# A change to a kernel

A Trainium2 kernel in raw Bass. Each change is traced through the code before it is run; then its result is given, and at the end why.

## The inputs

From the reference program:

~~~python
kernel_name = 'mk_flamingo_gated_d2_seqx_r8_03a5b6'
~~~

The reference program's inputs, by name, type and shape:

~~~text
x: float32 [8, 128, 128]
ctx_1024: float32 [8, 128, 128]
g_xattn: float32 [2]
g_ffn: float32 [2]
L0_xattn_W_q: float32 [128, 128]
L0_xattn_W_k: float32 [128, 128]
L0_xattn_W_v: float32 [128, 128]
L0_xattn_W_o: float32 [128, 128]
L0_xattn_b_o: float32 [128]
L0_ffn_w_gate: float32 [512, 128]
L0_ffn_w_up: float32 [512, 128]
L0_ffn_w_down: float32 [128, 512]
L1_ffn_attn_nw: float32 [128]
L1_ffn_attn_nb: float32 [128]
L1_ffn_wg: float32 [128, 8]
L1_ffn_inter_w: float32 [8, 128, 512]
L1_ffn_inter_b: float32 [8, 512]
L1_ffn_output_w: float32 [8, 512, 128]
L1_ffn_output_b: float32 [8, 128]
L1_ffn_res_inter_w: float32 [128, 512]
L1_ffn_res_inter_b: float32 [512]
L1_ffn_res_output_w: float32 [512, 128]
L1_ffn_res_output_b: float32 [128]
L1_ffn_res_coef: float32 [128, 2]
~~~

## The kernel

This version passes the check below. Parts that the changes do not touch are left out, as marked.

~~~python
from contextlib import ExitStack
import numpy as np
import concourse.bass as bass
from concourse import mybir
F32 = mybir.dt.float32
BF16 = mybir.dt.bfloat16
I32 = mybir.dt.int32
ALU = mybir.AluOpType
ACT = mybir.ActivationFunctionType
AX = mybir.AxisListType
P = 128
NB = 8
T = NB * P
H, DK = 16, 8
HU = 4
NU = H // HU
FI = 512
NC = FI // P
E = 8
CAP = T // E
ROWS = 6 * DK
MROW = 2
SLOT = 32
EPS = 1e-5
EPS_IN = 1e-12
ROUND = 12582912.0
NEG = -1e30
QMAX = 127.0
NO_TOKEN = 4 * T
TWO_ONES = float(np.array([0x3F803F80], np.uint32).view(np.float32)[0])
GROUP_ENDS = (3, 6, 7)
GROUP_OF = [sum(e < b for e in GROUP_ENDS) for b in range(NB)]
LOAD_OF = (0, 1, 1, 1, 2, 2, 2, 2)
CHUNKS = ((0, 1), (1, 2), (2, 4), (4, 8))
CHUNK_OF = (0, 1, 2, 2, 3, 3, 3, 3)
R2_BANKS = (6, 7, 2, 3)
def gated_flamingo(nc, a):
    ctx = ExitStack()
    with ctx:
        def sb(name, shape, dt=F32):
            return ctx.enter_context(nc.sbuf_tensor(name, shape, dt))
        def sem(name):
            return ctx.enter_context(nc.semaphore(name))
        def dram(name, shape, dt):
            return nc.dram_tensor(name, shape, dt, kind="Internal").ap()
        bank = [ctx.enter_context(nc.psum_tensor(f"bank{i}", [P, 512], F32)) for i in range(8)]
        q_dram = dram("q_dram", [6, P, T], BF16)
        k_dram = dram("k_dram", [6, P, T], BF16)
        disp_dram = dram("disp_dram", [E * CAP, P + 1], F32)
        moe_dram = dram("moe_dram", [T, P], F32)
        x = sb("x", [P, NB, P])
        ctx_tok = sb("ctx_tok", [P, NB, P])
        ctx_t = sb("ctx_t", [P, T])
        w_att = sb("w_att", [P, 4, P])
        wk, wq, wv, wo = (w_att[:, n, :] for n in range(4))
        rows = sb("rows", [P, ROWS_N])
        bo, g4, rob = rows[:, 0:P], rows[:, P:P + 4], rows[:, P + 4:2 * P + 4]
        ob = rows[:, 2 * P + 4:].rearrange("p (e d) -> p e d", e=E)
# ... lines 59 to 66 left out
        ones = sb("ones", [P, P])
        ones_b = sb("ones_b", [P, P], BF16)
        before_b = sb("before_b", [P, P], BF16)
        mask_b = sb("mask_b", [P, HU, P], BF16)
        half_neg = sb("half_neg", [P, 2])
        ranks = sb("ranks", [P, E])
# ... lines 73 to 89 left out
        rest = sb("rest", [P, 2, T])
        q_st = sb("q_st", [P, 2, H // 2, T // 2], BF16)
        k_st = sb("k_st", [P, 2, H // 2, T // 2], BF16)
        v_st = sb("v_st", [P, NB, H, SLOT])
# ... lines 94 to 170 left out
        def group(b):
            ends = (-1,) + GROUP_ENDS
            return slice(ends[GROUP_OF[b]] + 1, b + 1)
        def unit_cols(u):
            return u % 2, (u // 2) * HU
        def tokens(b):
            return slice(P * b, P * b + P)
        def chunk_tokens(i):
            return slice(P * CHUNKS[i][0], P * CHUNKS[i][1])
        def at(b):
            return b // 4, slice(P * (b % 4), P * (b % 4) + P)
        def piece(c):
            return c // 2, c % 2
        def piece_bank(c):
            i, kind = piece(c)
            lo_, hi_ = CHUNKS[i]
            return bank[BANK["proj_q" if kind else "proj_k", i]][:, 0:P * (hi_ - lo_)]
# ... lines 188 to 196 left out
                def step(i):
                    tok = chunk_tokens(i)
                    for need, p, count, first, step_ in runs:
                        sp.wait_ge(s[("part_h", "part_m", "part_l")[need]], 2 * i + kind + 1)
                        src = part[:, first:first + (count if step_ else 1), kind, tok]
                        if not step_:
                            src = src.to_broadcast([P, count, tok.stop - tok.start])
                        sp.dma_start(dr[p:p + count, :, tok].rearrange("r p t -> p r t"),
                                     src).then_inc(s[f"{out_sem}{i}"], 16)
                return step
            def read(st_, dr, out_sem, runs):
                def step(i):
                    sp.wait_ge(s[f"{out_sem}{i}"], 16 * len(runs))
                    sp.wait_ge(s["k_ones"], 2 if i == 3 else 1)
                    half, first = at(CHUNKS[i][0])
                    tok = chunk_tokens(i)
                    to = slice(first.start, first.start + tok.stop - tok.start)
                    for side in range(2):
                        sp.dma_start(st_[64 * side:64 * side + ROWS, half, :, to],
                                     dr[:, :, tok].rearrange("r (d s h) t -> s (r d) h t", d=DK,
                                                             s=2)[side]
                                     ).then_inc(s[f"qk_in{i}"], 16)
# ... lines 219 to 227 left out
            def load_ffn(b):
                sp.dma_start(w_raw[:, :, :], a["w_ffn"]).then_inc(s["wffn_in"], 16)
            def load_ctx(b):
                sp.dma_start(ctx_tok[:, :, :], a["ctx_tok"]).then_inc(s["ctxtok_in"], 16)
            def load_cols(b):
                sp.dma_start(cols[:, :], a["cols"]).then_inc(s["cols_in"], 16)
                sp.dma_start(rows[:, P + 4:], a["rows"][P + 4:].partition_broadcast(P)).then_inc(
                    s["rows2_in"], 16)
            def zero_out(b):
                sp.wait_ge(s["zeros_made"], 1)
                sp.dma_start(disp_dram.rearrange("(p c) d -> p (c d)", p=P),
                             zeros[:, :]).then_inc(s["zero_out"], 16)
                sp.dma_start(moe_dram.rearrange("(p c) d -> p (c d)", p=P),
                             zeros[:, 0:T]).then_inc(s["zero_out"], 16)
            def load_res(b):
                sp.dma_start(w_res[:, :], a["w_res"]).then_inc(s["wres_in"], 16)
            def load_iw(b):
                sp.dma_start(iw[:, :, :], a["iw"]).then_inc(s["iw_in"], 16)
            def load_ow(b):
                sp.dma_start(ow[:, :, :, :], a["ow"]).then_inc(s["ow_in"], 16)
# ... lines 248 to 272 left out
        def _(g):
            steps = [0]
            def then(ins):
                steps[0] += 1
                ins.then_inc(s["pool_step"], 1)
                g.wait_ge(s["pool_step"], steps[0])
            written = {}
            def mark(key, ins):
                steps[0] += 1
                written[key] = steps[0]
                ins.then_inc(s["pool_step"], 1)
            def needs(key):
                g.wait_ge(s["pool_step"], written[key])
# ... lines 286 to 290 left out
            def k_ones1(b):
                g.memset(k_st[:, 1, :, :].rearrange("p h t -> p (h t)").bitcast(F32),
                         TWO_ONES).then_inc(s["k_ones"], 1)
            def pow0(b):
                g.wait_ge(s["ln0_var"], b + 1)
                then(g.tensor_scalar(ve0[:, b:b + 1], mv0[:, b, 1:2], EPS, None, ALU.add))
                g.tensor_tensor(rs0[:, b:b + 1], ve0[:, b:b + 1], half_neg[:, 0:1],
                                ALU.pow).then_inc(s["ln0_rstd"], 1)
# ... lines 299 to 307 left out
            def zero_v(i):
                g.memset(v_st[:, 2 * i:2 * i + 2, :, :], 0.0).then_inc(s["vst_zero"], 1)
                g.wait_ge(s["vst_zero"], i + 1)
                g.memset(v_st[:, 2 * i:2 * i + 2, :, DK], 1.0).then_inc(s["v_ones"], 1)
            def make_zeros(b):
                g.memset(zeros[:, :], 0.0).then_inc(s["zeros_made"], 1)
            def make_routing(b):
                g.wait_ge(s["ones_made"], 1)
                g.affine_select(out=before_b[:, :], in_=ones_b[:, :], compare_op=ALU.is_ge,
                                fill=0.0, base=-1, pattern=[[1, P]],
# ... lines 318 to 322 left out
            def scale_bo(b):
                g.wait_ge(s["tanh_done"], 1)
                g.tensor_scalar(bo, bo, tg[:, 0:1], None, ALU.mult).then_inc(s["bo_scaled"], 1)
            def add_bo(b):
                g.wait_ge(s["bo_scaled"], 1)
                g.wait_ge(s["ln0_done"], b + 1)
                g.tensor_tensor(x[:, b, :], x[:, b, :], bo, ALU.add).then_inc(s["bo_added"], 1)
            def max_h(b):
                g.wait_ge(s["max_done"], NU * (b + 1))
                if b >= 2:
                    g.wait_ge(s["nmt_ready"], b - 1)
                mark(("max_h", b), g.tensor_copy(nm_p[:, b % 2, :, 0, :], nmax[:, b % 2]))
            def max_m(b):
                needs(("max_h", b))
                g.tensor_tensor(nm_p[:, b % 2, :, 1, :], nmax[:, b % 2], nm_p[:, b % 2, :, 0, :],
                                ALU.subtract).then_inc(s["nm_split"], 1)
            def mask_unit(u):
                def step(b):
                    n = NU * b + u
                    g.wait_ge(s["exp_done"], n + 1)
                    g.affine_select(out=pr[:, n % 4, :, :], in_=pr[:, n % 4, :, :],
                                    compare_op=ALU.is_ge, fill=0.0, base=0,
                                    pattern=[[0, HU], [1, P]],
                                    channel_multiplier=-1).then_inc(s["masked"], 1)
                return step
            def rstd(k, var_sem):
                def step(b):
                    m, v_ = mv[:, k, b], ve[:, k, b]
                    n = 2 if k == 2 else 1
                    g.wait_ge(s[var_sem], b + 1)
                    then(g.tensor_scalar(v_[:, 0:1], m[:, 1:2], EPS, None, ALU.add))
                    if k == 2:
                        then(g.tensor_scalar(v_[:, 1:2], v_[:, 0:1], EPS_IN, m[:, 1:2], ALU.mult,
                                             ALU.add))
                    mark((k, "rstd", b), g.tensor_tensor(
                        rs[:, k, b, 0:n], v_[:, 0:n], half_neg[:, 0:n], ALU.pow))
                return step
            def shift(k, out_sem):
                def step(b):
                    n = 1 if k == 2 else 0
                    needs((k, "rstd", b))
                    g.tensor_scalar(nmr[:, k, b:b + 1], mv[:, k, b, 0:1], rs[:, k, b, n:n + 1],
                                    -1.0, ALU.mult, ALU.mult).then_inc(s[out_sem], 1)
                return step
            def scl_f(b):
                g.wait_ge(s["f_inv"], b + 1)
                g.wait_ge(s["wstep_done"], 1)
                g.tensor_scalar(fa[:, b, 3:4], w_step[:, 3:4], fa[:, b, 1:2], None,
                                ALU.mult).then_inc(s["f_scl"], 1)
                g.tensor_scalar(fa[:, b, 4:5], fa[:, b, 1:2], fa[:, b, 1:2], w_step[:, 4:5],
                                ALU.mult, ALU.mult).then_inc(s["f_scl"], 1)
            def scl_d(b):
                g.wait_ge(s["ft_ready"], b + 1)
                g.tensor_scalar(fa[:, b, 8:9], fa[:, b, 6:7], w_step[:, 5:6], None,
                                ALU.mult).then_inc(s["d_scl"], 1)
            def scatter(b):
# ... lines 379 to 383 left out
                g.indirect_dma_start(
                    out=disp_dram, out_offset=bass.IndirectOffsetOnAxis(ap=put_i[:, b:b + 1], axis=0),
                    in_=z_tok[:, b, :], in_offset=None, bounds_check=E * CAP - 1,
                    oob_is_err=False).then_inc(s["put_out"], 16)
            steps_of = {"pow0": pow0, "make_mask": make_mask, "zero_v": zero_v,
                        "k_ones1": k_ones1, "make_zeros": make_zeros,
# ... lines 390 to 400 left out
            for e in range(E):
                g.wait_ge(s["y_done"], e + 1)
                g.indirect_dma_start(
                    out=moe_dram, out_offset=bass.IndirectOffsetOnAxis(ap=tok_i[:, e:e + 1], axis=0),
                    in_=y[:, e, :], in_offset=None, bounds_check=T - 1,
                    oob_is_err=False).then_inc(s["moe_out"], 16)
        @block.scalar
        def _(act):
# ... lines 409 to 412 left out
            def hi(c):
                i, kind = piece(c)
                act.wait_ge(s["projq_ready" if kind else "projk_ready"], i + 1)
                act.copy(part[:, 0, kind, chunk_tokens(i)], piece_bank(c)).then_inc(s["part_h"], 1)
            def mid(c):
                i, kind = piece(c)
                act.wait_ge(s["rest1"], c + 1)
                act.copy(part[:, 1, kind, chunk_tokens(i)],
                         rest[:, kind, chunk_tokens(i)]).then_inc(s["part_m"], 1)
            def copy_x(i):
                act.wait_ge(s["xt_ready"], i + 1)
                tok = chunk_tokens(i)
                act.copy(xn_t[:, tok], bank[BANK["turn_x", i]][:, 0:tok.stop - tok.start]).then_inc(
                    s["xt_copied"], 1)
            def tanh_w(b):
                act.wait_ge(s["rows_in"], 16)
                act.activation(tg[:, :], g4, ACT.Tanh).then_inc(s["tanh_done"], 1)
            def copy_v(i):
                act.wait_ge(s["v_ones"], i + 1)
                act.wait_ge(s["v_ready"], i + 1)
                act.copy(v_st[:, 2 * i:2 * i + 2, :, 0:DK],
                         bank[BANK["v_proj", i]][:, 0:2 * P].rearrange(
                             "p (b h d) -> p b h d", b=2, d=DK)).then_inc(s["v_copied"], 1)
            def copy_nm(b):
                act.wait_ge(s["nmt_ready"], b + 1)
                if b >= 2:
                    act.wait_ge(s[f"m_in{b % 2}"], 32 * (b // 2))
                act.copy(nm_t[:, b % 2, :], bank[BANK["turn_max", b]][
                    0:2 * MROW * NB, 0:P // 2].bitcast(BF16)).then_inc(s["nm_copied"], 1)
            def exp_unit(u):
                def step(b):
                    n = NU * b + u
                    act.wait_ge(s["st_ready"], n + 1)
                    if n >= 4:
                        act.wait_ge(s["pv_done"], n - 3)
                    act.activation(pr[:, n % 4, :, :],
                                   bank[BANK[f"scores_t{u}", b]][:, :].rearrange(
                                       "p (j q) -> p j q", j=HU),
                                   ACT.Exp, scale=float(DK) ** -0.5).then_inc(s["exp_done"], 1)
                return step
            def copy_o(b):
                act.wait_ge(s["pv_done"], NU * (b + 1))
                if b >= 2:
                    act.wait_ge(s["ot_ready"], b - 1)
                act.copy(o_sb[:, b % 2, :], bank[BANK["values0", b]][:, :]).then_inc(
                    s["o_copied"], 1)
            def copy_ct(b):
                act.wait_ge(s["ct_ready"], b + 1)
                if b >= 2:
                    act.wait_ge(s["wo_ready"], b - 1)
                act.copy(c_t[:, b % 2, :], bank[BANK["turn_c", b]][:, 0:P]).then_inc(
                    s["ct_copied"], 1)
            def norm(k, out, rstd_sem, used_sem, out_sem):
                def step(b):
                    act.wait_ge(s[rstd_sem], b + 1)
                    if b >= 2:
                        act.wait_ge(s[used_sem], b - 1)
                    act.activation(out[:, b % 2, :], x[:, b, :], ACT.Identity,
                                   bias=nmr[:, k, b:b + 1],
                                   scale=rs[:, k, b, 0:1]).then_inc(s[out_sem], 1)
                return step
            def norm_z(b):
                act.wait_ge(s["e_rstd"], b + 1)
                act.activation(z_tok[:, b, 0:P], x[:, b, :], ACT.Identity, bias=nmr[:, 2, b:b + 1],
                               scale=rs[:, 2, b, 1:2]).then_inc(s["z_ready"], 1)
            def round_f(b):
                act.wait_ge(s["f_inv"], b + 1)
                if b >= 2:
                    act.wait_ge(s["fqt_ready"], b - 1)
                act.activation(fr[:, b % 2, :], fx[:, b % 2, :], ACT.Copy, bias=ROUND,
                               scale=fa[:, b, 2:3]).then_inc(s["round_ready"], 1)
            def copy_fq(b):
                act.wait_ge(s["fqt_ready"], b + 1)
                if b >= 2:
                    act.wait_ge(s["up_ready"], b - 1)
                act.activation(fq_t[:, b % 2, :], bank[BANK["turn_fq", b]][:, 0:P], ACT.Copy,
                               bias=-ROUND).then_inc(s["fqt_copied"], 1)
            def tanh_g(b):
                act.wait_ge(s["f_scl"], 2 * b + 1)
                act.wait_ge(s["gate_ready"], b + 1)
                if b >= 2:
                    act.wait_ge(s["gate_read"], b - 1)
                act.activation(sg[:, b % 2, :], bank[BANK["gate", b]][:, :], ACT.Tanh,
                               scale=fa[:, b, 3:4]).then_inc(s["tanh_g"], 1)
            def round_ft(b):
                act.wait_ge(s["ft_ready"], b + 1)
                if b >= 2:
                    act.wait_ge(s["ftt_ready"], b - 1)
                act.activation(ftr[:, b % 2, :], ft[:, b % 2, :], ACT.Copy, bias=ROUND,
                               scale=fa[:, b, 7:8]).then_inc(s["ftr_ready"], 1)
            def copy_ft(b):
                act.wait_ge(s["ftt_ready"], b + 1)
                if b >= 2:
                    act.wait_ge(s["down_ready"], b - 1)
                act.activation(ftq_t[:, b % 2, :, :].rearrange("p c t -> p (c t)"),
                               bank[BANK["turn_ft", b]][:, :], ACT.Copy, bias=-ROUND).then_inc(
                                   s["ftt_copied"], 1)
            def copy_ax(b):
                act.wait_ge(s["axt_ready"], b + 1)
                if b >= 2:
                    act.wait_ge(s["as_ready"], b - 1)
                act.activation(ax_t[:, b % 2, :], bank[BANK["turn_ax", b]][:, 0:P], ACT.Copy,
                               scale=float(P) ** -0.5).then_inc(s["axt_copied"], 1)
            def exp_a(b):
                act.wait_ge(s["asc_ready"], b + 1)
                if b >= 2:
                    act.wait_ge(s["pt_ready"], b - 1)
                act.activation(ap_[:, b % 2, :], bank[BANK["att_scores", b]][:, 0:P], ACT.Exp,
                               bias=am[:, b, 0:1], accum_out=am[:, b, 1:2]).then_inc(
                                   s["p_done"], 1)
            def copy_pt(b):
                act.wait_ge(s["pt_ready"], b + 1)
                if b >= 2:
                    act.wait_ge(s["av_ready"], b - 1)
                act.activation(ap_t[:, b % 2, :], bank[BANK["turn_p", b]][:, 0:P], ACT.Copy,
                               scale=tg[:, 1:2]).then_inc(s["pt_copied"], 1)
            def copy_at(b):
                act.wait_ge(s["zt_ready"], b + 1)
                if b == 0:
                    act.wait_ge(s["cols_in"], 16)
                act.activation(a_t[:, tokens(b)], bank[BANK["turn_z", b]][:, 0:P], ACT.Identity,
                               bias=nb, scale=nw).then_inc(s["at_ready"], 1)
            def copy_lg(b):
                act.wait_ge(s["lg_ready"], b + 1)
                act.copy(lg[:, b, :], bank[BANK["logits", b]][:, 0:E + 2]).then_inc(
                    s["lg_copied"], 1)
            steps_of = {"hi": hi, "mid": mid, "copy_x": copy_x, "tanh_w": tanh_w, "copy_v": copy_v,
# ... lines 540 to 565 left out
        def _(v):
            steps = [0]
            def then(ins):
                steps[0] += 1
                ins.then_inc(s["dve_step"], 1)
                v.wait_ge(s["dve_step"], steps[0])
            written = {}
            def mark(key, ins):
                steps[0] += 1
                written[key] = steps[0]
                ins.then_inc(s["dve_step"], 1)
            def needs(key):
                v.wait_ge(s["dve_step"], written[key])
            v.memset(k_st[:, 0, :, :].rearrange("p h t -> p (h t)").bitcast(F32),
                     TWO_ONES).then_inc(s["k_ones"], 1)
            v.memset(ones[:, :], 1.0).then_inc(s["ones_made"], 1)
            v.memset(ones_b[:, :], 1.0).then_inc(s["ones_made"], 1)
            def stats0(b):
                v.wait_ge(s[f"x_in{LOAD_OF[b]}"], 16)
                mark(("stats0", b), v.bn_stats(st0[:, b, :], x[:, b, :]))
            def aggr0(b):
                needs(("stats0", b))
                v.bn_aggr(mv0[:, b, :], st0[:, b, :]).then_inc(s["ln0_var"], 1)
            def norm0(b):
                v.wait_ge(s["ln0_rstd"], b + 1)
                v.tensor_scalar(xn[:, b, :], x[:, b, :], mv0[:, b, 0:1], rs0[:, b:b + 1],
                                ALU.subtract, ALU.mult).then_inc(s["ln0_done"], 1)
            def rest_of(c):
                i, kind = piece(c)
                v.wait_ge(s["part_h"], c + 1)
                v.tensor_tensor(rest[:, kind, chunk_tokens(i)], piece_bank(c),
                                part[:, 0, kind, chunk_tokens(i)], ALU.subtract).then_inc(
                                    s["rest1"], 1)
            def lo(c):
                i, kind = piece(c)
                v.wait_ge(s["part_m"], c + 1)
                v.tensor_tensor(part[:, 2, kind, chunk_tokens(i)], rest[:, kind, chunk_tokens(i)],
                                part[:, 1, kind, chunk_tokens(i)], ALU.subtract).then_inc(
                                    s["part_l"], 1)
            def w_abs(n):
                v.wait_ge(s["wffn_in"], 16)
                v.tensor_reduce(w_sum[:, n:n + 1], w_raw[:, n, :], AX.X, ALU.add,
                                apply_absolute_value=True).then_inc(s["wsum_ready"], 1)
            def tern_step(b):
                v.wait_ge(s["wsum_all"], 1)
                v.tensor_scalar(w_step[:, 0:3], bank[BANK["sum_w", 0]][:, 0:3], 1.0 / (P * FI), EPS,
                                ALU.mult, ALU.max).then_inc(s["wstep_ready"], 1)
# ... lines 613 to 619 left out
            def tern_min(n):
                needs("w_inv")
                mark(("tern_min", n), v.tensor_scalar(w_raw[:, n, :], w_raw[:, n, :],
                                                      w_inv[:, n:n + 1], 1.0, ALU.mult, ALU.min))
            def tern_max(n):
                needs(("tern_min", n))
                mark(("tern_max", n), v.tensor_scalar(w_raw[:, n, :], w_raw[:, n, :], -1.0, ROUND,
                                                      ALU.max, ALU.add))
            def tern_out(n):
                needs(("tern_max", n))
                v.tensor_scalar(w_tern[:, n, :], w_raw[:, n, :], -ROUND, None, ALU.add).then_inc(
                    s["tern_ready"], 1)
            def max_unit(u):
                def step(b):
                    n = NU * b + u
                    side, hp = unit_cols(u)
                    v.wait_ge(s["s_ready"], n + 1)
                    if u == 0 and b >= 2:
                        v.wait_ge(s["nm_split"], b - 1)
                    v.tensor_reduce(nmax[:, b % 2, side, hp:hp + HU],
                                    bank[BANK[f"scores{u}", b]][:, :].rearrange(
                                        "p (j k) -> p j k", j=HU), AX.X,
                                    ALU.max, negate=True).then_inc(s["max_done"], 1)
                return step
            def recip_c(b):
                v.wait_ge(s["ot_ready"], b + 1)
                if b >= 2:
                    v.wait_ge(s["c_norm"], b - 1)
                mark(("recip_c", b), v.reciprocal(
                    rsum[:, b % 2, :], bank[BANK["turn_o", b]][:, :].rearrange(
                        "p (h c) -> p h c", c=SLOT)[:, :, DK]))
            def norm_c(b):
                needs(("recip_c", b))
                if b >= 2:
                    v.wait_ge(s["ct_ready"], b - 1)
                v.tensor_tensor(c_tok[:, b % 2], bank[BANK["turn_o", b]][:, :].rearrange(
                    "p (h c) -> p h c", c=SLOT)[:, :, 0:DK],
                    rsum[:, b % 2, :].unsqueeze(2).to_broadcast([P, H, DK]),
                    ALU.mult).then_inc(s["c_norm"], 1)
            def x1(b):
                v.wait_ge(s["wo_ready"], b + 1)
                v.wait_ge(s["bo_added"], b + 1)
                v.scalar_tensor_tensor(x[:, b, :], bank[BANK["out_proj", b]][:, 0:P], tg[:, 0:1],
                                       x[:, b, :], ALU.mult, ALU.add).then_inc(s["x1_done"], 1)
            def stats(k, x_sem):
                def step(b):
                    v.wait_ge(s[x_sem], b + 1)
                    mark((k, "stats", b), v.bn_stats(st[:, k, b, :], x[:, b, :]))
                return step
            def aggr(k, var_sem):
                def step(b):
                    needs((k, "stats", b))
                    v.bn_aggr(mv[:, k, b, :], st[:, k, b, :]).then_inc(s[var_sem], 1)
                return step
            def amax_f(b):
                v.wait_ge(s["f_norm"], b + 1)
                mark(("amax_f", b), v.tensor_reduce(fa[:, b, 0:1], fx[:, b % 2, :], AX.X,
                                                    ALU.max, apply_absolute_value=True))
            def step_f(b):
                needs(("amax_f", b))
                then(v.tensor_scalar(fa[:, b, 1:2], fa[:, b, 0:1], EPS, 1.0 / QMAX, ALU.max,
                                     ALU.mult))
                v.reciprocal(fa[:, b, 2:3], fa[:, b, 1:2]).then_inc(s["f_inv"], 1)
            def gate_t(b):
                v.wait_ge(s["tanh_g"], b + 1)
                if b >= 2:
                    v.wait_ge(s["ftr_ready"], b - 1)
                v.scalar_tensor_tensor(ft[:, b % 2, :], sg[:, b % 2, :], 1.0,
                                       bank[BANK["gate", b]][:, :], ALU.add,
                                       ALU.mult).then_inc(s["gate_read"], 1)
            def up_t(b):
                v.wait_ge(s["gate_read"], b + 1)
                v.wait_ge(s["up_ready"], b + 1)
                v.wait_ge(s["f_scl"], 2 * b + 2)
                v.scalar_tensor_tensor(ft[:, b % 2, :], bank[BANK["up", b]][:, :], fa[:, b, 4:5],
                                       ft[:, b % 2, :], ALU.mult, ALU.mult).then_inc(
                                           s["up_read"], 1)
            def amax_t(b):
                v.wait_ge(s["up_read"], b + 1)
                mark(("amax_t", b), v.tensor_reduce(fa[:, b, 5:6], ft[:, b % 2, :], AX.X,
                                                    ALU.max, apply_absolute_value=True))
            def step_t(b):
                needs(("amax_t", b))
                then(v.tensor_scalar(fa[:, b, 6:7], fa[:, b, 5:6], EPS, 1.0 / QMAX, ALU.max,
                                     ALU.mult))
                v.reciprocal(fa[:, b, 7:8], fa[:, b, 6:7]).then_inc(s["ft_ready"], 1)
            def x2(b):
                v.wait_ge(s["down_ready"], b + 1)
                v.wait_ge(s["d_scl"], b + 1)
                v.scalar_tensor_tensor(x[:, b, :], bank[BANK["down", b]][:, 0:P], fa[:, b, 8:9],
                                       x[:, b, :], ALU.mult, ALU.add).then_inc(s["x2_done"], 1)
            def max_a(b):
                v.wait_ge(s["as_ready"], b + 1)
                v.tensor_reduce(am[:, b, 0:1], bank[BANK["att_scores", b]][:, 0:P], AX.X,
                                ALU.max, negate=True).then_inc(s["asc_ready"], 1)
            def recip_a(b):
                v.wait_ge(s["p_done"], b + 1)
                mark(("recip_a", b), v.reciprocal(am[:, b, 2:3], am[:, b, 1:2]))
            def x3(b):
                needs(("recip_a", b))
                v.wait_ge(s["av_ready"], b + 1)
                v.scalar_tensor_tensor(x[:, b, :], bank[BANK["att_values", b]][:, 0:P],
                                       am[:, b, 2:3], x[:, b, :], ALU.mult, ALU.add).then_inc(
                                           s["x3_done"], 1)
# ... lines 724 to 814 left out
            def x5(b):
                v.wait_ge(s["r2_ready"], b + 1)
                v.wait_ge(s["coef_ready"], b + 1)
                v.scalar_tensor_tensor(x[:, b, :], bank[R2_BANKS[b % 4]][:, 0:P],
                                       coef[:, 0, b:b + 1], x[:, b, :], ALU.mult,
                                       ALU.add).then_inc(s["x5_done"], 1)
            def x6(b):
                v.wait_ge(s["x5_done"], b + 1)
                v.wait_ge(s[f"moe_in{b // 4}"], 16)
                v.scalar_tensor_tensor(x[:, b, :], moe[:, b, :], coef[:, 1, b:b + 1], x[:, b, :],
                                       ALU.mult, ALU.add).then_inc(s["x6_done"], 1)
# ... lines 826 to 832 left out
        def _(pe):
            last_use = {}
            def take(k, reader, count):
                if k in last_use:
                    pe.wait_ge(s[last_use[k][0]], last_use[k][1])
                last_use[k] = (reader, count)
                return bank[k]
            pe.wait_ge(s["watt_in"], 16)
            def proj_k(i):
                lo_, hi_ = CHUNKS[i]
                pe.wait_ge(s[f"ctx_in{LOAD_OF[hi_ - 1]}"], 16)
                o = take(BANK["proj_k", i], "rest1", 2 * i + 1)
                pe.matmul(o[:, 0:P * (hi_ - lo_)], wk, ctx_t[:, chunk_tokens(i)], start=True,
                          stop=True).then_inc(s["projk_ready"], 1)
            def turn_x(i):
                lo_, hi_ = CHUNKS[i]
                if i == 0:
                    pe.wait_ge(s["ident_made"], 1)
                pe.wait_ge(s["ln0_done"], hi_)
                o = take(BANK["turn_x", i], "xt_copied", i + 1)
                for b in range(lo_, hi_):
                    last = pe.transpose(o[:, P * (b - lo_):P * (b - lo_) + P], xn[:, b, :],
                                        ident[:, :])
                last.then_inc(s["xt_ready"], 1)
            def proj_q(i):
                lo_, hi_ = CHUNKS[i]
                pe.wait_ge(s["xt_copied"], i + 1)
                o = take(BANK["proj_q", i], "rest1", 2 * i + 2)
                pe.matmul(o[:, 0:P * (hi_ - lo_)], wq, xn_t[:, chunk_tokens(i)], start=True,
                          stop=True).then_inc(s["projq_ready"], 1)
            def v_proj(i):
                pe.wait_ge(s["wvo_in"], 16)
                o = take(BANK["v_proj", i], "v_copied", i + 1)
                for n in range(2):
                    b = 2 * i + n
                    pe.wait_ge(s[f"ctx_in{LOAD_OF[b]}"], 16)
                    last = pe.matmul(o[:, P * n:P * n + P], ctx_t[:, tokens(b)], wv, start=True,
                                     stop=True)
                last.then_inc(s["v_ready"], 1)
            def scores(u):
                def step(b):
                    n = NU * b + u
                    side, hp = unit_cols(u)
                    rows_ = slice(64 * side, 64 * side + ROWS)
                    half, tok = at(b)
                    if n == 0:
                        pe.wait_ge(s["identb_made"], 1)
                        pe.wait_ge(s["mask_made"], 1)
                    if u == 0:
                        pe.wait_ge(s[f"qk_in{CHUNK_OF[b]}"], 64)
                    o = take(BANK[f"scores{u}", b], "max_done", n + 1)
                    pe.matmul(o[:, :], ident_b[:, :], mask_b[:, :, :].rearrange("p j k -> p (j k)"),
                              start=True, stop=False)
                    for j in range(HU):
                        last = pe.matmul(o[:, P * j:P * j + P], q_st[rows_, half, hp + j, tok],
                                         k_st[rows_, half, hp + j, tok], start=False,
                                         stop=(j == HU - 1))
                    last.then_inc(s["s_ready"], 1)
                return step
            def turn_max(b):
                pe.wait_ge(s["nm_split"], b + 1)
                o = take(BANK["turn_max", b], "nm_copied", b + 1)
                pe.transpose(o[0:2 * MROW * NB, 0:P // 2].bitcast(BF16),
                             nm_p[:, b % 2].rearrange("p s c h -> p (s c h)"),
                             ident_b[:, :]).then_inc(s["nmt_ready"], 1)
            def scores_t(u):
                def step(b):
                    n = NU * b + u
                    side, hp = unit_cols(u)
                    rows_ = slice(64 * side, 64 * side + ROWS + MROW)
                    half, tok = at(b)
                    if u == 0:
                        pe.wait_ge(s[f"m_in{b % 2}"], 32 * (b // 2 + 1))
                    o = take(BANK[f"scores_t{u}", b], "exp_done", n + 1)
                    for j in range(HU):
                        last = pe.matmul(o[:, P * j:P * j + P], k_st[rows_, half, hp + j, tok],
                                         q_st[rows_, half, hp + j, tok], start=True, stop=True)
                    last.then_inc(s["st_ready"], 1)
                return step
            def values(u):
                def step(b):
                    n = NU * b + u
                    if u == 0:
                        pe.wait_ge(s["v_copied"], b // 2 + 1)
                    o = (take(BANK["values0", b], "o_copied", b + 1) if u == 0
                         else bank[BANK["values0", b]])
                    pe.wait_ge(s["masked"], n + 1)
                    for j in range(HU):
                        last = pe.matmul(o[SLOT * j:SLOT * j + SLOT, P * u:P * u + P],
                                         v_st[:, b, HU * u + j, :], pr[:, n % 4, j, :], start=True,
                                         stop=True)
                    last.then_inc(s["pv_done"], 1)
                return step
            def turn_o(b):
                pe.wait_ge(s["o_copied"], b + 1)
                o = take(BANK["turn_o", b], "c_norm", b + 1)
                for u in range(NU):
                    last = pe.transpose(o[:, P * u:P * u + P], o_sb[:, b % 2, P * u:P * u + P],
                                        ident[:, :])
                last.then_inc(s["ot_ready"], 1)
            def turn_c(b):
                pe.wait_ge(s["c_norm"], b + 1)
                o = take(BANK["turn_c", b], "ct_copied", b + 1)
                pe.transpose(o[:, 0:P], c_tok[:, b % 2].rearrange("p h d -> p (h d)"),
                             ident[:, :]).then_inc(s["ct_ready"], 1)
            def out_proj(b):
                pe.wait_ge(s["ct_copied"], b + 1)
                o = take(BANK["out_proj", b], "x1_done", b + 1)
                pe.matmul(o[:, 0:P], c_t[:, b % 2, :], wo, start=True, stop=True).then_inc(
                    s["wo_ready"], 1)
            def sum_w(b):
                pe.wait_ge(s["ones_made"], 2)
                pe.wait_ge(s["wsum_ready"], 3)
                o = take(BANK["sum_w", 0], "wstep_ready", 1)
                pe.matmul(o[:, 0:3], ones[:, :], w_sum[:, :], start=True, stop=True).then_inc(
                    s["wsum_all"], 1)
            def turn_fq(b):
                pe.wait_ge(s["round_ready"], b + 1)
                o = take(BANK["turn_fq", b], "fqt_copied", b + 1)
                pe.transpose(o[:, 0:P], fr[:, b % 2, :], ident[:, :]).then_inc(s["fqt_ready"], 1)
            def gate(b):
                if b == 0:
                    pe.wait_ge(s["tern_ready"], 2)
                pe.wait_ge(s["fqt_copied"], b + 1)
                o = take(BANK["gate", b], "gate_read", b + 1)
                pe.matmul(o[:, :], fq_t[:, b % 2, :], w_tern[:, 0, :], start=True,
                          stop=True).then_inc(s["gate_ready"], 1)
            def up(b):
                pe.wait_ge(s["fqt_copied"], b + 1)
                o = take(BANK["up", b], "up_read", b + 1)
                pe.matmul(o[:, :], fq_t[:, b % 2, :], w_tern[:, 1, :], start=True,
                          stop=True).then_inc(s["up_ready"], 1)
            def turn_ft(b):
                pe.wait_ge(s["ftr_ready"], b + 1)
                o = take(BANK["turn_ft", b], "ftt_copied", b + 1)
                for k in range(NC):
                    last = pe.transpose(o[:, P * k:P * k + P], ftr[:, b % 2, P * k:P * k + P],
                                        ident[:, :])
                last.then_inc(s["ftt_ready"], 1)
            def down(b):
                if b == 0:
                    pe.wait_ge(s["tern_ready"], 3)
                pe.wait_ge(s["ftt_copied"], b + 1)
                o = take(BANK["down", b], "x2_done", b + 1)
                for k in range(NC):
                    last = pe.matmul(o[:, 0:P], ftq_t[:, b % 2, k, :],
                                     w_tern[:, 2, P * k:P * k + P], start=(k == 0),
                                     stop=(k == NC - 1))
                last.then_inc(s["down_ready"], 1)
            def turn_ax(b):
                pe.wait_ge(s["ax_ready"], b + 1)
                o = take(BANK["turn_ax", b], "axt_copied", b + 1)
                pe.transpose(o[:, 0:P], ax[:, b % 2, :], ident[:, :]).then_inc(s["axt_ready"], 1)
            def att_scores(b):
                pe.wait_ge(s["axt_copied"], b + 1)
                o = take(BANK["att_scores", b], "p_done", b + 1)
                pe.matmul(o[:, 0:P], ident_b[:, :], mask_b[:, 0, :], start=True, stop=False)
                pe.matmul(o[:, 0:P], ax_t[:, b % 2, :], ctx_t[:, tokens(b)], start=False,
                          stop=True).then_inc(s["as_ready"], 1)
            def turn_p(b):
                pe.wait_ge(s["p_done"], b + 1)
                o = take(BANK["turn_p", b], "pt_copied", b + 1)
                pe.transpose(o[:, 0:P], ap_[:, b % 2, :], ident[:, :]).then_inc(s["pt_ready"], 1)
            def att_values(b):
                if b == 0:
                    pe.wait_ge(s["ctxtok_in"], 16)
                pe.wait_ge(s["pt_copied"], b + 1)
                o = take(BANK["att_values", b], "x3_done", b + 1)
                pe.matmul(o[:, 0:P], ap_t[:, b % 2, :], ctx_tok[:, b, :], start=True,
                          stop=True).then_inc(s["av_ready"], 1)
            def turn_z(b):
                pe.wait_ge(s["z_ready"], b + 1)
                o = take(BANK["turn_z", b], "at_ready", b + 1)
                pe.transpose(o[:, 0:P], z_tok[:, b, 0:P], ident[:, :]).then_inc(s["zt_ready"], 1)
            def logits(b):
                pe.wait_ge(s["at_ready"], b + 1)
                o = take(BANK["logits", b], "lg_copied", b + 1)
                pe.matmul(o[:, 0:E + 2], a_t[:, tokens(b)], wgc, start=True,
                          stop=True).then_inc(s["lg_ready"], 1)
            def places(b):
                pe.wait_ge(s["onehot_ready"], GROUP_OF[b] + 1)
                o = take(BANK["places", b], "loc_read", GROUP_OF[b] + 1)
                for q in range(group(b).start, b + 1):
                    for before in range(q + 1):
                        last = pe.matmul(o[:, E * q:E * q + E],
                                         (before_b if before == q else ones_b)[:, :],
                                         onehot_b[:, before, :], start=(before == 0),
                                         stop=(before == q))
                last.then_inc(s["loc_ready"], 1)
            def hidden_res(n):
                half, k = n // NC, n % NC
                if n == 0:
                    pe.wait_ge(s["wres_in"], 16)
                pe.wait_ge(s["at_ready"], NB // 2 * (half + 1))
                o = take(BANK["hres", n], "rh_ready", n + 1)
                pe.matmul(o[:, :], ri[:, P * k:P * k + P], a_t[:, 512 * half:512 * half + 512],
                          start=True, stop=True).then_inc(s["r1_ready"], 1)
            steps_of = {"proj_k": proj_k, "turn_x": turn_x, "proj_q": proj_q, "v_proj": v_proj,
                        "turn_max": turn_max, "turn_o": turn_o, "turn_c": turn_c,
                        "out_proj": out_proj, "sum_w": sum_w,
                        "turn_fq": turn_fq, "gate": gate, "up": up, "turn_ft": turn_ft,
                        "down": down, "turn_ax": turn_ax, "att_scores": att_scores,
                        "turn_p": turn_p, "att_values": att_values, "turn_z": turn_z,
                        "logits": logits, "places": places, "hres": hidden_res}
            steps_of.update({f"scores{u}": scores(u) for u in range(NU)})
            steps_of.update({f"scores_t{u}": scores_t(u) for u in range(NU)})
            steps_of.update({f"values{u}": values(u) for u in range(NU)})
            for name, b in PE_ORDER:
                steps_of[name](b)
            def output_res(b):
                if b % 4 == 0:
                    pe.wait_ge(s["rh_ready"], NC * (b // 4 + 1))
                take(R2_BANKS[b % 4], "x5_done", b + 1)
                for k in range(NC):
                    last = pe.matmul(bank[R2_BANKS[b % 4]][:, 0:P], rh[:, k, P * b:P * b + P],
                                     ro[:, k, :], start=(k == 0), stop=(k == NC - 1))
                last.then_inc(s["r2_ready"], 1)
            for half in range(2):
                pe.wait_ge(s[f"disp_in{half}"], 16)
                take(2 + half, "dt_copied", half + 1)
                for e in range(4 * half, 4 * half + 4):
                    last = pe.transpose(bank[2 + half][:, P * (e % 4):P * (e % 4) + P],
                                        disp[:, e, 0:P], ident[:, :])
                last.then_inc(s["dt_ready"], 1)
            pe.wait_ge(s["iw_in"], 16)
            pe.wait_ge(s["ow_in"], 16)
            def hidden(e):
                pe.wait_ge(s["dt_copied"], e // 4 + 1)
                take(e % 2, "h_done", NC * (e + 1))
                for k in range(NC):
                    last = pe.matmul(bank[e % 2][:, P * k:P * k + P], iw[:, e, P * k:P * k + P],
                                     d_t[:, e, :], start=True, stop=True)
                last.then_inc(s["h_ready"], 1)
            hidden(0)
            for e in range(E):
                if e + 1 < E:
                    hidden(e + 1)
                pe.wait_ge(s["h_done"], NC * (e + 1))
                take(4 + e % 2, "y_done", e + 1)
                for k in range(NC):
                    last = pe.matmul(bank[4 + e % 2][:, 0:P], h_t[:, e % 2, k, :], ow[:, e, k, :],
                                     start=(k == 0), stop=(k == NC - 1))
                last.then_inc(s["y_ready"], 1)
            for b in range(NB):
                output_res(b)
def order(text):
    return [(name, int(b)) for name, b in (word.split("@")[0].split(":") for word in text.split())]
def banks(text):
    return {(name, int(b)): int(k) for name, b, k in
            (word.replace("@", ":").split(":") for word in text.split() if "@" in word)}
Q_RUNS = ((0, 0, 3, 0, 0), (1, 3, 2, 1, 0), (2, 5, 1, 2, 0))
K_RUNS = ((0, 5, 1, 0, 1), (1, 3, 2, 0, 1), (2, 0, 3, 0, 1))
ROWS_N = P + 4 + P + E * P
COLS_N = 2 + E + 2 + NC + E * NC
SP_ORDER = order("""
    wr_k:0 rd_k:0 wr_q:0 wr_k:1 load_ffn:0 wr_q:1 rd_q:0 rd_k:1 wr_k:2 rd_q:1 wr_q:2 wr_k:3
    rd_k:2 load_ctx:0 rd_q:2 rd_k:3 put_m:0 load_cols:0 wr_q:3 put_m:1 put_m:2 rd_q:3 put_m:3
    zero_out:0 load_res:0 put_m:4 put_m:5 put_m:6 put_m:7 load_iw:0 load_ow:0""")
PE_TEXT = """
    proj_k:0@0 proj_k:1@1 proj_k:2@2 turn_x:0@3 proj_k:3@4 proj_q:0@5 turn_x:1@6 v_proj:0@7
    proj_q:1@0 v_proj:1@3 v_proj:2@6 turn_x:2@5 v_proj:3@1 proj_q:2@0 scores0:0@2 scores1:0@5
    scores2:0@7 turn_x:3@0 scores3:0@3 scores0:1@4 proj_q:3@2 scores1:1@5 scores2:1@7
    turn_max:0@0 scores3:1@3 sum_w:0@6 scores0:2@4 scores1:2@5 scores2:2@1 scores3:2@2
    turn_max:1@0 scores_t0:0@7 scores_t1:0@3 scores_t2:0@4 scores_t3:0@5 scores0:3@0 values0:0@1
    scores1:3@7 scores2:3@2 values1:0 turn_max:2@3 values2:0 scores_t0:1@4 scores_t1:1@6
    scores_t2:1@5 scores_t3:1@0 values3:0 scores3:3@7 values0:1@3 values1:1 scores_t0:2@4
    turn_o:0@2 scores_t1:2@6 scores_t2:2@5 scores_t3:2@0 turn_max:3@1 turn_c:0@7 values2:1
    scores0:4@4 scores1:4@2 scores2:4@6 values3:1 out_proj:0@1 scores3:4@7 scores_t0:3@5
    turn_o:1@4 values0:2@2 scores0:5@6 turn_c:1@3 scores1:5@1 scores2:5@0 turn_max:4@7
    out_proj:1@4 scores_t1:3@5 scores_t2:3@3 scores_t3:3@6 values1:2 values2:2 turn_fq:0@1
    values3:2 scores3:5@7 values0:3@0 scores0:6@4 gate:0@5 turn_o:2@3 scores_t0:4@6
    scores_t1:4@1 scores_t2:4@7 scores_t3:4@2 turn_max:5@4 turn_c:2@5 scores1:6@6 scores2:6@3
    turn_fq:1@4 out_proj:2@5 values1:3 values2:3 values3:3 up:0@6 scores_t0:5@4 gate:1@3
    scores3:6@5 turn_o:3@1 values0:4@7 scores0:7@0 up:1@6 turn_ft:0@2 turn_c:3@3 scores_t1:5@1
    scores_t2:5@4 down:0@5 out_proj:3@2 scores_t3:5@3 turn_max:6@6 values1:4 scores1:7@6
    scores2:7@2 values2:4 turn_fq:2@0 values3:4 turn_ft:1@1 values0:5@6 scores_t0:6@4
    scores3:7@5 turn_o:4@0 gate:2@3 scores_t1:6@2 scores_t2:6@7 down:1@4 scores_t3:6@5
    turn_c:4@1 up:2@0 turn_fq:3@4 values1:5 turn_ax:0@3 out_proj:4@1 gate:3@4 values2:5
    values3:5 up:3@0 values0:6@2 turn_max:7@3 turn_ft:2@1 values1:6 att_scores:0@4 turn_o:5@7
    values2:6 down:2@6 values3:6 turn_c:5@0 turn_ft:3@5 out_proj:5@1 turn_p:0@3 turn_o:6@7
    turn_fq:4@6 scores_t0:7@0 att_values:0@4 down:3@1 scores_t1:7@2 scores_t2:7@3 scores_t3:7@7
    turn_c:6@5 values0:7@4 gate:4@0 out_proj:6@1 turn_fq:5@2 up:4@6 values1:7 values2:7 gate:5@5
    up:5@3 turn_ax:1@1 values3:7 att_scores:1@7 turn_o:7@0 turn_ft:4@2 turn_p:1@6 turn_ax:2@1
    turn_c:7@4 att_values:1@5 out_proj:7@7 att_scores:2@3 turn_ft:5@0 turn_ax:3@6 down:4@4
    turn_p:2@1 att_scores:3@7 turn_fq:6@5 att_values:2@2 turn_z:0@3 turn_p:3@6 logits:0@4
    att_values:3@1 gate:6@2 up:6@7 turn_ax:4@3 att_scores:4@6 down:5@5 turn_fq:7@4 turn_z:1@1
    gate:7@2 up:7@3 turn_p:4@0 turn_ft:6@7 logits:1@4 att_values:4@6 turn_z:2@5 down:6@2
    logits:2@1 turn_ft:7@0 turn_ax:5@3 turn_z:3@4 att_scores:5@7 down:7@5 logits:3@6 turn_ax:6@1
    turn_p:5@2 att_scores:6@3 att_values:5@0 turn_z:4@4 places:3@5 turn_ax:7@7 turn_p:6@6
    logits:4@1 att_scores:7@2 att_values:6@0 turn_p:7@3 turn_z:5@4 att_values:7@7 logits:5@6
    turn_z:6@5 logits:6@1 turn_z:7@0 places:6@2 logits:7@3 hres:0@4 hres:1@7 hres:2@6 hres:3@5
    places:7@1 hres:4@0 hres:5@3 hres:6@2 hres:7@1"""
PE_ORDER = order(PE_TEXT)
BANK = banks(PE_TEXT)
ACT_ORDER = order("""
    hi:0 mid:0 copy_x:0 hi:1 hi:2 copy_x:1 tanh_w:0 mid:1 mid:2 hi:3 hi:4 mid:3 mid:4 copy_x:2
    copy_v:0 hi:5 hi:6 copy_v:1 mid:5 mid:6 copy_x:3 copy_v:2 hi:7 copy_v:3 copy_nm:0 mid:7
    copy_nm:1 exp0:0 exp1:0 exp2:0 exp3:0 copy_nm:2 exp0:1 exp1:1 exp2:1 exp3:1 copy_o:0 exp0:2
    exp1:2 copy_nm:3 copy_ct:0 exp2:2 copy_o:1 exp3:2 exp0:3 copy_ct:1 norm_f:0 copy_nm:4
    round_f:0 exp1:3 exp2:3 exp3:3 copy_fq:0 copy_o:2 tanh_g:0 norm_f:1 exp0:4 copy_nm:5
    copy_ct:2 round_f:1 copy_fq:1 exp1:4 exp2:4 copy_o:3 tanh_g:1 exp3:4 round_ft:0 norm_f:2
    exp0:5 copy_ft:0 copy_ct:3 copy_nm:6 round_ft:1 exp1:5 round_f:2 exp2:5 copy_fq:2 exp3:5
    copy_o:4 norm_f:3 exp0:6 copy_ft:1 tanh_g:2 round_f:3 norm_a:0 copy_ct:4 copy_fq:3 exp1:6
    copy_ax:0 tanh_g:3 round_ft:2 exp2:6 copy_o:5 exp3:6 copy_ft:2 copy_nm:7 round_ft:3 norm_f:4
    copy_ct:5 exp_a:0 copy_o:6 round_f:4 copy_pt:0 copy_ft:3 exp0:7 norm_f:5 exp1:7 copy_fq:4
    copy_ct:6 round_f:5 exp2:7 tanh_g:4 exp3:7 copy_fq:5 norm_a:1 tanh_g:5 copy_ax:1 copy_o:7
    round_ft:4 exp_a:1 norm_a:2 norm_f:6 copy_pt:1 copy_ct:7 copy_ax:2 round_ft:5 norm_a:3
    copy_ft:4 exp_a:2 copy_ax:3 round_f:6 copy_pt:2 norm_z:0 exp_a:3 copy_at:0 copy_pt:3
    copy_fq:6 copy_lg:0 norm_a:4 tanh_g:6 norm_f:7 copy_ax:4 copy_ft:5 round_f:7 norm_z:1
    copy_fq:7 exp_a:4 tanh_g:7 round_ft:6 copy_at:1 copy_pt:4 norm_z:2 copy_lg:1 copy_ft:6
    copy_at:2 round_ft:7 copy_lg:2 norm_a:5 norm_z:3 copy_ax:5 copy_ft:7 copy_at:3 norm_a:6
    exp_a:5 copy_lg:3 copy_ax:6 copy_pt:5 norm_z:4 norm_a:7 exp_a:6 copy_at:4 copy_ax:7
    copy_pt:6 copy_lg:4 exp_a:7 norm_z:5 copy_pt:7 copy_at:5 copy_lg:5 norm_z:6 copy_at:6
    copy_lg:6 norm_z:7 copy_at:7 copy_lg:7""")
DVE_ORDER = order("""
# ... lines 1148 to 1170 left out
POOL_ORDER = order("""
# ... lines 1172 to 1187 left out
    def heads(w):
        return w.T.reshape(P, 2, 2, HU, DK).transpose(0, 4, 2, 1, 3).reshape(P, P)
# ... lines 1190 to 1209 left out
def kernel(**inputs):
# ... lines 1211 to 1215 left out
    aps = {n: nc.dram_tensor(f"{n}_in", v.shape, F32, kind="ExternalInput").ap()
           for n, v in arrays.items()}
    aps["out"] = nc.dram_tensor("tokens_out", (P, NB, P), F32, kind="ExternalOutput").ap()
# ... lines 1219 to 1222 left out
~~~

## The check

Each version is built for the chip and then run in the instruction-level simulator with its race detector on. The run must end, and the outputs must be finite and agree with the reference within bounds. A version can fail by a data race, a semaphore race, a deadlock, NaN or inf, wrong values, a read of memory that it has not written, or a refusal by the build. The simulator fills memory that was never written with NaN and refuses most reads of bytes that still belong to an earlier tile.

## Change 1, to the kernel above

~~~diff
--- before.py
+++ after.py
@@ -872,8 +872,6 @@
             def scores(u):
                 def step(b):
                     n = NU * b + u
-                    side, hp = unit_cols(u)
-                    rows_ = slice(64 * side, 64 * side + ROWS)
                     half, tok = at(b)
                     if n == 0:
                         pe.wait_ge(s["identb_made"], 1)
@@ -883,11 +881,17 @@
                     o = take(BANK[f"scores{u}", b], "max_done", n + 1)
                     pe.matmul(o[:, :], ident_b[:, :], mask_b[:, :, :].rearrange("p j k -> p (j k)"),
                               start=True, stop=False)
-                    for j in range(HU):
-                        last = pe.matmul(o[:, P * j:P * j + P], q_st[rows_, half, hp + j, tok],
-                                         k_st[rows_, half, hp + j, tok], start=False,
-                                         stop=(j == HU - 1))
-                    last.then_inc(s["s_ready"], 1)
+                    if u % 2:
+                        for j in range(HU):
+                            for w in (u - 1, u):
+                                side, hp = unit_cols(w)
+                                rows_ = slice(64 * side, 64 * side + ROWS)
+                                o = bank[BANK[f"scores{w}", b]]
+                                last = pe.matmul(o[:, P * j:P * j + P], q_st[rows_, half, hp + j, tok],
+                                                 k_st[rows_, half, hp + j, tok], start=False,
+                                                 stop=(j == HU - 1))
+                                if j == HU - 1:
+                                    last.then_inc(s["s_ready"], 1)
                 return step
             def turn_max(b):
                 pe.wait_ge(s["nm_split"], b + 1)
@@ -898,16 +902,20 @@
             def scores_t(u):
                 def step(b):
                     n = NU * b + u
-                    side, hp = unit_cols(u)
-                    rows_ = slice(64 * side, 64 * side + ROWS + MROW)
                     half, tok = at(b)
                     if u == 0:
                         pe.wait_ge(s[f"m_in{b % 2}"], 32 * (b // 2 + 1))
-                    o = take(BANK[f"scores_t{u}", b], "exp_done", n + 1)
-                    for j in range(HU):
-                        last = pe.matmul(o[:, P * j:P * j + P], k_st[rows_, half, hp + j, tok],
-                                         q_st[rows_, half, hp + j, tok], start=True, stop=True)
-                    last.then_inc(s["st_ready"], 1)
+                    take(BANK[f"scores_t{u}", b], "exp_done", n + 1)
+                    if u % 2:
+                        for j in range(HU):
+                            for w in (u - 1, u):
+                                side, hp = unit_cols(w)
+                                rows_ = slice(64 * side, 64 * side + ROWS + MROW)
+                                o = bank[BANK[f"scores_t{w}", b]]
+                                last = pe.matmul(o[:, P * j:P * j + P], k_st[rows_, half, hp + j, tok],
+                                                 q_st[rows_, half, hp + j, tok], start=True, stop=True)
+                                if j == HU - 1:
+                                    last.then_inc(s["st_ready"], 1)
                 return step
             def values(u):
                 def step(b):
~~~

### Trace

1. The diff, in its order.
   - `scores` hunk 1: drops the per-step `side, hp` and `rows_`.
   - `scores` hunk 2: the mask matmul stays in each step. The four head matmuls of unit u-1 move into step u (u odd), alternating with unit u's. They touch banks `BANK["scores{w}", b]`, `q_st`, `k_st` and `s_ready`.
   - `scores_t` hunk: `take` stays in every step. The matmuls and `st_ready` increments of the even unit move into the odd step. They touch banks `BANK["scores_t{w}", b]`, `k_st`, `q_st` and `st_ready`.
   - `PE_TEXT`, `ACT_ORDER` and the readers do not change.

2. Operands. `unit_cols(w)` gives side 0 for the even unit and side 1 for the odd one. For u=1, w=0 reads partitions 0:48 and w=1 reads 64:112, both with hp 0. For u=3, w=2 and w=3 give hp 4. In `scores_t` the rows are 0:50 and 64:114. Start partitions 0 and 64 are the same as before, and both operands of each matmul share `rows_`. Shapes are unchanged and no new bytes are read, so operand legality is settled.

3. Do two row tiles write one PSUM bank at the same time? The skill page on PSUM says two TensorE writes from different row tiles of one tiling mode into one bank × quadrant collide. The alternation therefore needs distinct banks per pair. Score pairs: b=0 has 2,5 and 7,3; b=1 has 4,5 and 7,3; b=3 has 0,7 and 2,7; b=7 has 0,6 and 2,5. All are distinct. `scores_t` pairs: b=0 has 7,3 and 4,5; b=1 has 4,6 and 5,0; b=2 has 4,6 and 5,2... The text reads `scores_t2:2@5 scores_t3:2@0`, so that last pair is 5,0. For b=3 the text has `scores_t0:3@5` and `scores_t1:3@5`: the same bank twice. This needs following, first through `take`.

4. Semaphore counts. In the pair loop the j == 3 trip increments for w=u-1 and then for w=u. The skill page on TensorE says matmuls complete in program order, so `s_ready` and `st_ready` still climb in unit order. For b=0, u=1, `st_ready` goes to 1 then 2, and `exp0:0` waits for 1. The counts keep their meaning, but the increment for unit u-1 now comes after everything that stands between the two steps in `PE_ORDER`.

5. Does anything between an even and an odd scores step need the even unit's result? Some of the early gaps:
   - `scores2:0 turn_x:3@0 scores3:0`: bank 0 was last `proj_q:2`, read through `rest1`, and `turn_x:3` waits for `ln0_done` 8. Whether DVE reaches `norm0:7` before the max of unit 2 lies in the omitted `DVE_ORDER`, so this gap stays open.
   - `scores0:1 proj_q:3@2 scores1:1`: bank 2 was last `scores0:0`, reader `max_done` 1, whose matmuls were issued in `scores1:0`. The take itself is satisfied.
   - `scores2:1 turn_max:0@0 scores3:1`: it needs `nm_split` 1, which rests on `max_done` 4, all from b=0. The printed lines allow it.
   - `scores2:3 ... scores3:3@7`: bank 7 was last `scores1:3`, reader `max_done` 14. Units 12 and 13 were both issued in `scores1:3`, so this take can be met.

6. The `scores_t` gaps, starting with b=2: `scores_t0:2@4 turn_o:0@2 scores_t1:2@6`. `turn_o:0` waits for `o_copied` 1. In `ACT_ORDER`, `copy_o:0` stands before `exp0:2`, so it does not depend on the delayed unit. Bank 2 was last `scores2:3`, `max_done` 15, issued in `scores3:3`. This gap holds no cycle on the printed lines.

7. The gap at b=3. PE text: `scores_t0:3@5 turn_o:1@4 values0:2@2 scores0:5@6 turn_c:1@3 scores1:5@1 scores2:5@0 turn_max:4@7 out_proj:1@4 scores_t1:3@5`.
   - `scores_t0:3`: n = 12. `take(5)` waits for `exp_done` 11 (`scores_t2:2`). `exp2:2` needs `pv_done` 7, given by `values2:1`, already issued. The step then sets `last_use[5] = ("exp_done", 13)` and issues no matmul.
   - `turn_o:1`: `o_copied` 2 comes from `copy_o:1`, which precedes `exp3:2 exp0:3`. It can go.
   - `out_proj:1`: `pe.wait_ge(s["ct_copied"], b + 1)`, so it waits for 2. The second increment comes from `copy_ct:1`. ACT text: `copy_o:1 exp3:2 exp0:3 copy_ct:1`. `exp0:3` runs `act.wait_ge(s["st_ready"], n + 1)` with n = 12, so 13.
   - Who raises `st_ready` to 13? Blocks 0 to 2 give exactly 12. The thirteenth increment is at j == 3, w = 0 inside `scores_t1:3`, which PE reaches only after `out_proj:1`.
   PE waits for ACT and ACT waits for PE, with no other source of either increment. The cycle does not depend on timing.

8. The shared bank from step 3, taken alone. `scores_t1:3` calls `take(5, ...)`, which emits `pe.wait_ge(exp_done, 13)` for unit 12. `exp0:3` needs `st_ready` 13, issued only after that wait. This closes a second cycle, so even without `out_proj:1` the step would block on itself. The row-tile collision in bank 5 is never reached, since no matmul of that pair is issued.

9. Can another failure come earlier? Up to block 3, each pair writes two distinct banks and both have passed their `take` before the first head matmul. The mask matmul with `start=True` precedes the accumulations in each bank, and `take` keeps other users out until `max_done`. An earlier stall through the unseen DVE or Pool orders would be a deadlock too. No unordered access shows in the printed lines.

10. Weighing. Certain on every schedule: the PE/ACT cycle at `out_proj:1` against `exp0:3`, with the self-block at `scores_t1:3` behind it. Below them is a possible earlier stall in the omitted orders, of the same kind. The bank collision is unreachable. The forecast is a deadlock: the simulator should stop with PE waiting on `ct_copied` 2 and ACT on `st_ready` 13, unless an unseen order stalls it sooner.

Verdict before the run: it deadlocks (chance of passing: 2 in 100).

### Result

The version deadlocked.

~~~text
DeadlockException: Deadlock detected!
simulate(): machine quiescent with 9 timeline(s) still parked — deadlock:
  Core 0: PL waits for ACT, ACT waits for PE, PE waits for PL.
  Core 0: PL is stuck at I-348 (TensorScalarAffineSelect, kernel.py:343): exp_done (Sem157) is 12 and must be >= 13. ACT I-793 (Activation, kernel.py:448) would add 1, but comes 1 instruction after I-792, where ACT is stuck; 19 more instructions would add to it.
  Core 0: ACT is stuck at I-792 (EventSemaphore, just before kernel.py:448): st_ready (Sem156) is 12 and must be >= 13. PE I-2390 (Matmult, kernel.py:915) would add 1, but comes 10 instructions after I-2378, where PE is stuck; 19 more instructions would add to it.
  Core 0: PE is stuck at I-2378 (EventSemaphore, just before kernel.py:899): nm_split (Sem151) is 4 and must be >= 5. PL I-350 (TensorTensor, kernel.py:337) would add 1, but comes 1 instruction after I-348, where PL is stuck; 3 more instructions would add to it.
  Core 0: SP is stuck at I-162 (EventSemaphore, just before kernel.py:225): nm_copied (Sem153) is 4 and must be >= 5. ACT I-800 (TensorCopy, kernel.py:440) would add 1, but comes 5 instructions after I-792, where ACT is stuck; 3 more instructions would add to it.
  Core 0: DVE is stuck at I-1425 (TensorReduce, kernel.py:639): s_ready (Sem149) is 22 and must be >= 23. PE I-2428 (Matmult, kernel.py:890)
~~~

## Why change 1 failed

Another version passed the same check. Against the failing version (the hunks that bear on the fault; 4 others are left out):

~~~diff
--- before.py
+++ after.py
@@ -872,6 +873,8 @@
             def scores(u):
                 def step(b):
                     n = NU * b + u
+                    side, hp = unit_cols(u)
+                    rows_ = slice(64 * side, 64 * side + ROWS)
                     half, tok = at(b)
                     if n == 0:
                         pe.wait_ge(s["identb_made"], 1)
@@ -881,17 +884,11 @@
                     o = take(BANK[f"scores{u}", b], "max_done", n + 1)
                     pe.matmul(o[:, :], ident_b[:, :], mask_b[:, :, :].rearrange("p j k -> p (j k)"),
                               start=True, stop=False)
-                    if u % 2:
-                        for j in range(HU):
-                            for w in (u - 1, u):
-                                side, hp = unit_cols(w)
-                                rows_ = slice(64 * side, 64 * side + ROWS)
-                                o = bank[BANK[f"scores{w}", b]]
-                                last = pe.matmul(o[:, P * j:P * j + P], q_st[rows_, half, hp + j, tok],
-                                                 k_st[rows_, half, hp + j, tok], start=False,
-                                                 stop=(j == HU - 1))
-                                if j == HU - 1:
-                                    last.then_inc(s["s_ready"], 1)
+                    for j in range(HU):
+                        last = pe.matmul(o[:, P * j:P * j + P], q_st[rows_, half, hp + j, tok],
+                                         k_st[rows_, half, hp + j, tok], start=False,
+                                         stop=(j == HU - 1))
+                    last.then_inc(s["s_ready"], 1)
                 return step
             def turn_max(b):
                 pe.wait_ge(s["nm_split"], b + 1)
@@ -902,20 +899,16 @@
             def scores_t(u):
                 def step(b):
                     n = NU * b + u
+                    side, hp = unit_cols(u)
+                    rows_ = slice(64 * side, 64 * side + ROWS + MROW)
                     half, tok = at(b)
                     if u == 0:
                         pe.wait_ge(s[f"m_in{b % 2}"], 32 * (b // 2 + 1))
-                    take(BANK[f"scores_t{u}", b], "exp_done", n + 1)
-                    if u % 2:
-                        for j in range(HU):
-                            for w in (u - 1, u):
-                                side, hp = unit_cols(w)
-                                rows_ = slice(64 * side, 64 * side + ROWS + MROW)
-                                o = bank[BANK[f"scores_t{w}", b]]
-                                last = pe.matmul(o[:, P * j:P * j + P], k_st[rows_, half, hp + j, tok],
-                                                 q_st[rows_, half, hp + j, tok], start=True, stop=True)
-                                if j == HU - 1:
-                                    last.then_inc(s["st_ready"], 1)
+                    o = take(BANK[f"scores_t{u}", b], "exp_done", n + 1)
+                    for j in range(HU):
+                        last = pe.matmul(o[:, P * j:P * j + P], k_st[rows_, half, hp + j, tok],
+                                         q_st[rows_, half, hp + j, tok], start=True, stop=True)
+                    last.then_inc(s["st_ready"], 1)
                 return step
             def values(u):
                 def step(b):
~~~

Step `scores_t0:3` now only runs its `m_in` wait and `take`. Its head matmuls and its `st_ready` increment (the 13th) are issued in `scores_t1:3`. Between the two in `PE_TEXT` stands `turn_max:4`, which runs `pe.wait_ge(s["nm_split"], b + 1)`, so it needs 5.

The message gives the cycle:
- PE parks at I-2378 with `nm_split` at 4.
- The fifth increment is Pool's I-350, behind I-348 (`mask_unit`), which needs `exp_done` 13.
- That comes from ACT's I-793 (`exp0:3`), behind I-792, which needs `st_ready` 13.
- That increment is PE's I-2390, ten instructions after I-2378.

Blocks 0 to 2 give 3 × 4 = 12, the value shown. DVE at `s_ready` 22 is likely a bystander: `scores2:5` likewise defers its increment to `scores3:5`, behind the parked PE.

The passing version issues the matmuls and `last.then_inc(s["st_ready"], 1)` inside each step, before `turn_max:4`. This cures the cycle. It restores the same form for `s_ready`.

The rule comes from the code and the message: an increment placed behind a wait in one in-order stream cannot feed that wait. A chip would be harmed too (not run), since the Trainium skill's page on debugging hangs names an unsatisfiable set of semaphore waits as a cause of hangs.

The trace in hindsight. Step 7 decided it: it found that `st_ready` 13 lies inside `scores_t1:3` while ACT's `exp0:3` waits for it, as the message shows.

Step 10 is false in "the simulator should stop with PE waiting on `ct_copied` 2": PE stops earlier, at `turn_max:4`, on `nm_split` at least 5. Step 7 listed `turn_max:4@7` and passed over it. The Pool order that closes this cycle is left out, and steps 9 and 10 allowed for an earlier stall there.

The result settles step 5's doubt about `turn_x:3`, since PE got past it. The second cycle of step 8, on bank 5, follows from the code but was not reached. The passing version lacks it, because `scores_t0:3` issues its matmuls before `scores_t1:3` takes bank 5.

To carry over. When matmuls and their semaphore increment are deferred to a later step of a fixed issue order, list every step in between and follow each of its waits through the other engines. Check also that the paired steps do not take the same bank.
